# A change to a kernel

A Trainium2 kernel in raw Bass. Each change is traced through the code before it is run; then its result is given, and at the end why.

## The inputs

From the reference program:

~~~python
kernel_name = 'mk_cond_resid_d2_seqx_r8_dc9c1e'
~~~

The reference program's inputs, by name, type and shape:

~~~text
x: float32 [32, 128, 128]
cond_1024: float32 [32, 128]
L0_cond_Wxz: float32 [128, 128]
L0_cond_bxz: float32 [128]
L0_cond_Whz: float32 [128, 128]
L0_cond_bhz: float32 [128]
L0_cond_Wxr: float32 [128, 128]
L0_cond_bxr: float32 [128]
L0_cond_Whr: float32 [128, 128]
L0_cond_bhr: float32 [128]
L0_cond_Wxh: float32 [128, 128]
L0_cond_bxh: float32 [128]
L0_cond_Whh: float32 [128, 128]
L0_cond_bhh: float32 [128]
L0_cond_Whq: float32 [128, 128]
L0_cond_bhq: float32 [128]
L1_cond_router_w: float32 [8, 128]
L1_cond_router_t_w: float32 [8, 128]
L1_cond_router_bias: float32 [8]
L1_cond_sw1: float32 [256, 128]
L1_cond_sw3: float32 [256, 128]
L1_cond_sw2: float32 [128, 256]
L1_cond_rw1: float32 [8, 64, 128]
L1_cond_rw2: float32 [8, 128, 64]
~~~

## The kernel

This version passes the check below.

~~~python
from contextlib import ExitStack
import concourse.bass as bass
from concourse import mybir
F32 = mybir.dt.float32
BF16 = mybir.dt.bfloat16
F16 = mybir.dt.float16
U32 = mybir.dt.uint32
ALU = mybir.AluOpType
ACT = mybir.ActivationFunctionType
AX_X = mybir.AxisListType.X
P = 128
B, T, C, E = 32, 128, 128, 8
GS = 8
GT = GS * B
GROUPS = T // GS
TILES = GT // P
PAIR_BANK = (0, 1, 2, 2)
SHARED = 2
PAIRS = 4
WARM_UP = 20
TOP_STEP = 4
EPS = 1e-9
EULER = 2.718281828459045
W_Q = 0
W_SW1 = W_Q + C
W_SW3 = W_SW1 + SHARED * P
W_RW1 = W_SW3 + SHARED * P
W_SW2 = W_RW1 + PAIRS * P
W_RW2 = W_SW2 + SHARED * C
W_ROUTER = W_RW2 + PAIRS * C
W_ROUTER_T = W_ROUTER + E
W_END = W_ROUTER_T + E
S_COND = 0
S_BHQ = S_COND + P
S_RBIAS = S_BHQ + 1
S_IOTA = S_RBIAS + TILES * E
S_BIAS_IN = S_IOTA + TILES * E
S_BIAS_REC = S_BIAS_IN + 3
S_END = S_BIAS_REC + 3
R_KEPT, Z_KEPT, H_RESET, R_UPD, Z_UPD, RW_END = (P * i for i in range(6))
def gru_moe_program(nc: bass.Bass, x_t, w_in, w_rec, w_moe, small, selectors, identity, gate_of_rows, out_t):
    with ExitStack() as ctx:
        def sb(name, shape, dtype=F32):
            return ctx.enter_context(nc.sbuf_tensor(name, shape, dtype))
        def sem(name):
            return ctx.enter_context(nc.semaphore(name))
        def bank(name):
            return ctx.enter_context(nc.psum_tensor(name, [P, 512], F32))
        x_ring = sb("x_ring", [P, 2, GT])
        w_in_sb = sb("w_in_sb", [P, 3 * P])
        w_rec_sb = sb("w_rec_sb", [P, 3 * P])
        w_scaled = sb("w_scaled", [P, RW_END])
        w_rest = sb("w_rest", [P, RW_END])
        w_split = sb("w_split", [P, 3, RW_END], BF16)
        moe_w = sb("moe_w", [P, W_END])
        small_sb = sb("small_sb", [P, S_END])
        sel_sb = sb("sel_sb", [3 * E, PAIRS, P], BF16)
        ident = sb("ident", [P, P], BF16)
        bias_sum = sb("bias_sum", [P, 3])
        bias_rest = sb("bias_rest", [P, 3])
        bias_part = sb("bias_part", [P, 3, 3], BF16)
        bias_t = sb("bias_t", [9, P], BF16)
        gate_rows = sb("gate_rows", [9, 3, GT], BF16)
        zeros = sb("zeros", [P, GT], BF16)
        table_out = sb("table_out", [P, 1])
        tanh_r = sb("tanh_r", [P, B])
        tanh_z = sb("tanh_z", [P, B])
        cand = sb("cand", [P, B])
        reset = sb("reset", [P, B])
        reset_high = sb("reset_high", [P, B], F16)
        reset_low = sb("reset_low", [P, B], F16)
        kept = sb("kept", [P, B])
        kept_high = sb("kept_high", [P, B], F16)
        kept_low = sb("kept_low", [P, B], F16)
        upd = sb("upd", [P, B])
        upd_high = sb("upd_high", [P, B], F16)
        upd_low = sb("upd_low", [P, B], F16)
        g_hist = sb("g_hist", [P, 2, GT])
        x1 = sb("x1", [P, 2, GT])
        silu_tanh = sb("silu_tanh", [P, SHARED, GT])
        silu_a = sb("silu_a", [P, SHARED, GT])
        hid_s = sb("hid_s", [P, 2, SHARED, GT])
        gelu = sb("gelu", [P, PAIRS, GT])
        hid_r = sb("hid_r", [P, PAIRS, GT])
        out_sb = sb("out_sb", [P, 2, GT])
        t_bias = sb("t_bias", [P, TILES, E])
        euler = sb("euler", [P, TILES, E])
        unit = sb("unit", [P, TILES, E])
        epsilon = sb("epsilon", [P, TILES])
        neg_logit = sb("neg_logit", [P, TILES, E])
        exp_neg = sb("exp_neg", [P, TILES, E])
        one_plus = sb("one_plus", [P, TILES, E])
        score = sb("score", [P, TILES, E])
        sel_score = sb("sel_score", [P, TILES, E])
        top8 = sb("top8", [P, TILES, 8])
        top8_at = sb("top8_at", [P, TILES, 8], U32)
        first = sb("first", [P, TILES, E])
        second = sb("second", [P, TILES, E])
        mask = sb("mask", [P, TILES, E])
        chosen = sb("chosen", [P, TILES, E])
        denom = sb("denom", [P, TILES])
        denom_eps = sb("denom_eps", [P, TILES])
        inverse = sb("inverse", [P, TILES])
        gate_scale = sb("gate_scale", [P, TILES])
        even_gate = sb("even_gate", [P, TILES])
        by_score = sb("by_score", [P, TILES, E])
        by_half = sb("by_half", [P, TILES, E])
        combine = sb("combine", [P, TILES, E])
        comb_rest = sb("comb_rest", [P, TILES, E])
        comb_parts = sb("comb_parts", [P, TILES, 3, E], BF16)
        comb_t = sb("comb_t", [3 * E, GT], BF16)
        bank_r, bank_z, bank_h = bank("bank_r"), bank("bank_z"), bank("bank_h")
        work = [bank("work0"), bank("work1"), bank("work2")]
        bank_o = bank("bank_o")
        bank_m = bank("bank_m")
        y_ps = bank_m[:, 0:GT]
        score_ps = bank_m[:, GT:GT + TILES * E]
        bias_ps = bank_m[0:9, 384:384 + P // 2].bitcast(BF16)
        comb_ps = bank_m[0:3 * E, 384:384 + GT // 2].bitcast(BF16)
        small_loaded, w_in_loaded, w_rec_loaded, moe_loaded = sem("small_loaded"), sem("w_in_loaded"), sem("w_rec_loaded"), sem("moe_loaded")
        x_loaded, out_free = [sem("x_loaded0"), sem("x_loaded1")], [sem("out_free0"), sem("out_free1")]
        setup_step, zeroed, bias_split, bias_turned, bias_ready = sem("setup_step"), sem("zeroed"), sem("bias_split"), sem("bias_turned"), sem("bias_ready")
        w_reset_ready, w_gates_ready = sem("w_reset_ready"), sem("w_gates_ready")
        g_init, tb_ps_done, table_ready, moe_scaled = sem("g_init"), sem("tb_ps_done"), sem("table_ready"), sem("moe_scaled")
        r_pre, z_pre, h_pre = sem("r_pre"), sem("z_pre"), sem("h_pre")
        r_ready, z_ready, cand_ready = sem("r_ready"), sem("z_ready"), sem("cand_ready")
        reset_ready, kept_ready, upd_ready = sem("reset_ready"), sem("kept_ready"), sem("upd_ready")
        g_done = sem("g_done")
        y_done, scores_done, comb_t_done = sem("y_done"), sem("scores_done"), sem("comb_t_done")
        silu_pre, gelu_pre, out_done = sem("silu_pre"), sem("gelu_pre"), sem("out_done")
        silu_tanh_done, gelu_done, comb_copied = sem("silu_tanh_done"), sem("gelu_done"), sem("comb_copied")
        x1_done, silu_a_done, hid_s_done, hid_r_done = sem("x1_done"), sem("silu_a_done"), sem("hid_s_done"), sem("hid_r_done")
        final_done, late_gates_done = sem("final_done"), sem("late_gates_done")
        neg_done, score_done, top_done, top_at_done = sem("neg_done"), sem("score_done"), sem("top_done"), sem("top_at_done")
        picked_done, denom_done, inverse_done, scale_done = sem("picked_done"), sem("denom_done"), sem("inverse_done"), sem("scale_done")
        exp_done, one_plus_done, sel_done = sem("exp_done"), sem("one_plus_done"), sem("sel_done")
        constants_set, mask_done, denom_eps_done = sem("constants_set"), sem("mask_done"), sem("denom_eps_done")
        gated_done, combine_done, comb_rest_done, parts_done = sem("gated_done"), sem("combine_done"), sem("comb_rest_done"), sem("parts_done")
        def top_half(t):
            return t.bitcast(BF16)[:, 1::2]
        def over_groups(eng, group):
            group(0, 0, 0)
            group(1, 1, 1)
            with eng.Fori(1, GROUPS // 2 - 1) as pair:
                group(pair * 2, 0, None)
                group(pair * 2 + 1, 1, None)
            group(GROUPS - 2, 0, GROUPS - 2)
            group(GROUPS - 1, 1, GROUPS - 1)
        def has_next(at):
            return at is None or at < GROUPS - 1
        def has_a(at):
            return at is None or at >= 1
        def has_b(at):
            return at is None or at >= 2
        def late_hidden(pair):
            return (bank_r, bank_z)[pair // 2][:, pair % 2 * GT:(pair % 2 + 1) * GT]
        def late_gate(pair):
            return (work[0], work[1], work[2], bank_h)[pair][:, 0:GT]
        block = ctx.enter_context(nc.Block())
        @block.sync
        def _(sp):
            for half in out_free:
                sp.sem_inc(half, 16)
            sp.dma_start(x_ring[:, 0, :], x_t[:, 0:GT]).then_inc(x_loaded[0], 16)
            sp.dma_start(w_in_sb[:, :], w_in).then_inc(w_in_loaded, 16)
            sp.dma_start(x_ring[:, 1, :], x_t[:, GT:2 * GT]).then_inc(x_loaded[1], 16)
            sp.dma_start(moe_w[:, :], w_moe).then_inc(moe_loaded, 16)
            sp.dma_start(sel_sb[:, :, :], selectors).then_inc(moe_loaded, 16)
            def store(k, parity):
                sp.wait_ge(final_done, k - 1)
                sp.dma_start(out_t[:, bass.ds((k - 2) * GT, GT)], out_sb[:, parity, :]).then_inc(out_free[parity], 16)
            def group(k, parity, at):
                if has_a(at) and has_next(at):
                    sp.wait_ge(x1_done, k)
                    sp.dma_start(x_ring[:, 1 - parity, :],
                                 x_t[:, bass.ds((k + 1) * GT, GT)]).then_inc(x_loaded[1 - parity], 16)
                if has_b(at):
                    store(k, parity)
            over_groups(sp, group)
            store(GROUPS, 0)
            store(GROUPS + 1, 1)
            for half in out_free:
                sp.wait_ge(half, 16 + 16 * GROUPS // 2)
        @block.tensor
        def _(pe):
            def recur(dst, col, weights, data, part):
                for m in range(3 - part):
                    last = pe.matmul(dst[:, col:col + B], w_split[:, m, weights:weights + P], data,
                                     start=False, stop=True, skip_group_check=True)
                return last
            def project(dst, gate, parity):
                pe.matmul(dst[:, 0:GT], w_in_sb[:, gate * P:(gate + 1) * P], x_ring[:, parity, :],
                          start=True, stop=True, skip_group_check=True)
                pe.matmul(dst[:, 0:GT], bias_t[:, :], gate_rows[:, gate, :],
                          start=False, stop=True, skip_group_check=True)
            def keep_warm(n):
                for _ in range(n):
                    pe.matmul(bank_o[:, 0:GT], zeros[:, 0:P], zeros[:, :], start=True, stop=True)
            def weights(col, width=P):
                return moe_w[:, col:col + width]
            def read_out(k, a):
                pe.wait_ge(g_done, k * GS)
                if not (type(k) is int and k == 1):
                    pe.wait_ge(comb_copied, k - 1)
                pe.matmul(y_ps, weights(W_Q), g_hist[:, a, :], start=True, stop=True).then_inc(y_done, 1)
            def router(k, a, tile):
                if tile == 0:
                    pe.wait_ge(x1_done, k)
                mm = pe.matmul(score_ps[:, tile * E:(tile + 1) * E], x1[:, a, tile * P:(tile + 1) * P],
                               weights(W_ROUTER, E), start=True, stop=True)
                if tile == TILES - 1:
                    mm.then_inc(scores_done, 1)
            def shared_hidden(k, a, chunk, with_b):
                if with_b:
                    pe.wait_ge(hid_r_done, (k - 2) * PAIRS + chunk + 1)
                dst = work[chunk]
                pe.matmul(dst[:, 0:GT], weights(W_SW1 + chunk * P), x1[:, a, :], start=True, stop=True)
                pe.matmul(dst[:, GT:2 * GT], weights(W_SW3 + chunk * P), x1[:, a, :],
                          start=True, stop=True).then_inc(silu_pre, 1)
            def routed_hidden(k, b, pair):
                if pair == 0:
                    pe.wait_ge(comb_copied, k - 1)
                    pe.wait_ge(hid_s_done, (k - 1) * SHARED)
                elif pair == 3:
                    pe.wait_ge(hid_r_done, (k - 2) * PAIRS + 3)
                dst = work[PAIR_BANK[pair]]
                pe.matmul(dst[:, GT:2 * GT], sel_sb[:, pair, :], comb_t[:, :], start=True, stop=True)
                pe.matmul(dst[:, 0:GT], weights(W_RW1 + pair * P), x1[:, b, :],
                          start=True, stop=True).then_inc(gelu_pre, 1)
            def out_shared(k, b, chunk):
                pe.matmul(bank_o[:, 0:GT], weights(W_SW2 + chunk * C), hid_s[:, b, chunk, :],
                          start=(chunk == 0), stop=False)
            def out_routed(k, pair):
                pe.wait_ge(hid_r_done, (k - 2) * PAIRS + pair + 1)
                mm = pe.matmul(bank_o[:, 0:GT], weights(W_RW2 + pair * C), hid_r[:, pair, :],
                               start=False, stop=(pair == PAIRS - 1))
                if pair == PAIRS - 1:
                    mm.then_inc(out_done, 1)
            def turn_gates(k):
                pe.wait_ge(parts_done, k)
                for tile in range(TILES):
                    mm = pe.transpose(comb_ps[:, tile * P:(tile + 1) * P],
                                      comb_parts[:, tile, :, :].rearrange("p m e -> p (m e)"), ident[:, :])
                mm.then_inc(comb_t_done, 1)
            pe.wait_ge(zeroed, 1)
            keep_warm(WARM_UP)
            pe.wait_ge(bias_split, 1)
            pe.transpose(bias_ps, bias_part[:, :, :].rearrange("p m g -> p (m g)"), ident[:, :]).then_inc(bias_turned, 1)
            pe.wait_ge(x_loaded[0], 16)
            pe.wait_ge(w_in_loaded, 16)
            pe.wait_ge(w_rec_loaded, 16)
            pe.wait_ge(bias_ready, 1)
            cond = small_sb[:, S_COND:S_COND + B]
            project(bank_r, 0, 0)
            pe.matmul(bank_r[:, 0:B], w_rec_sb[:, 0:P], cond,
                      start=False, stop=True, skip_group_check=True).then_inc(r_pre, 1)
            project(bank_z, 1, 0)
            pe.matmul(bank_z[:, 0:B], w_rec_sb[:, P:2 * P], cond,
                      start=False, stop=True, skip_group_check=True).then_inc(z_pre, 1)
            project(bank_h, 2, 0)
            pe.wait_ge(w_reset_ready, 1)
            def group(k, parity, at):
                a, b = 1 - parity, parity
                def fill(slot):
                    if has_a(at):
                        if slot == (0, 0):
                            read_out(k, a)
                        if slot == (1, 0):
                            router(k, a, 0)
                        if slot == (1, 1):
                            router(k, a, 1)
                        if slot in ((2, 1), (3, 1)):
                            shared_hidden(k, a, slot[0] - 2, has_b(at))
                    if has_b(at):
                        pair = {(0, 1): 0, (1, 1): 1, (2, 0): 2, (4, 1): 3}.get(slot)
                        if pair is not None:
                            routed_hidden(k, b, pair)
                        chunk = {(0, 1): 0, (3, 0): 1}.get(slot)
                        if chunk is not None:
                            out_shared(k, b, chunk)
                        pair = {(4, 0): 0, (5, 0): 1, (5, 1): 2, (6, 0): 3}.get(slot)
                        if pair is not None:
                            out_routed(k, pair)
                    elif at is not None:
                        keep_warm(2 if has_a(at) else 3)
                    if has_a(at) and slot == (7, 1):
                        turn_gates(k)
                for s in range(GS):
                    nxt = ((s + 1) % GS) * B
                    for part, data in enumerate((reset_high, reset_low)):
                        pe.wait_ge(reset_ready, (k * GS + s) * 3 + 2 * part + 1)
                        mm = recur(bank_h, s * B, H_RESET, data[:, :], part)
                    mm.then_inc(h_pre, 1)
                    if at == 0 and s == 0:
                        pe.wait_ge(w_gates_ready, 1)
                    if at == 0 and s == GS // 2:
                        pe.wait_ge(moe_scaled, 1)
                        pe.matmul(score_ps[:, 0:E], small_sb[:, S_COND:S_COND + P], weights(W_ROUTER_T, E),
                                  start=True, stop=True).then_inc(tb_ps_done, 1)
                    fill((s, 0))
                    if has_next(at) and s == GS - 1:
                        pe.wait_ge(z_ready, k * GS + GS)
                        project(bank_z, 1, 1 - parity)
                    if has_next(at) or s < GS - 1:
                        pe.wait_ge(kept_ready, (k * GS + s) * 3 + 3)
                        for dst, w in ((bank_r, R_KEPT), (bank_z, Z_KEPT)):
                            for part, data in enumerate((kept_high, kept_low)):
                                recur(dst, nxt, w, data[:, :], part)
                        parts = (upd_high, upd_low)
                        for part, data in enumerate(parts):
                            pe.wait_ge(upd_ready, (k * GS + s) * 3 + 2 * part + 1)
                            mm = recur(bank_r, nxt, R_UPD, data[:, :], part)
                        mm.then_inc(r_pre, 1)
                        for part, data in enumerate(parts):
                            mm = recur(bank_z, nxt, Z_UPD, data[:, :], part)
                        mm.then_inc(z_pre, 1)
                    if has_next(at) and s == GS - 2:
                        pe.wait_ge(x_loaded[1 - parity], x_count(k, parity))
                        pe.wait_ge(r_ready, k * GS + GS)
                        project(bank_r, 0, 1 - parity)
                    if has_next(at) and s == GS - 1:
                        pe.wait_ge(cand_ready, k * GS + GS)
                        project(bank_h, 2, 1 - parity)
                    fill((s, 1))
            def x_count(k, parity):
                return (k + 1 - (1 - parity)) * 8 + 16
            over_groups(pe, group)
            k, a, b = GROUPS, 1, 0
            read_out(k, a)
            routed_hidden(k, b, 0)
            pe.wait_ge(final_done, k - 2)
            out_shared(k, b, 0)
            router(k, a, 0)
            router(k, a, 1)
            routed_hidden(k, b, 1)
            routed_hidden(k, b, 2)
            out_shared(k, b, 1)
            shared_hidden(k, a, 0, True)
            shared_hidden(k, a, 1, True)
            out_routed(k, 0)
            out_routed(k, 1)
            routed_hidden(k, b, 3)
            out_routed(k, 2)
            out_routed(k, 3)
            for pair in range(PAIRS):
                mm = pe.matmul(late_hidden(pair), weights(W_RW1 + pair * P), x1[:, a, :], start=True, stop=True)
                if pair % 2:
                    mm.then_inc(gelu_pre, 2)
            pe.wait_ge(final_done, k - 1)
            pe.wait_ge(hid_s_done, k * SHARED)
            out_shared(k + 1, a, 0)
            out_shared(k + 1, a, 1)
            turn_gates(k)
            pe.wait_ge(comb_copied, k)
            for pair in range(PAIRS):
                pe.matmul(late_gate(pair), sel_sb[:, pair, :], comb_t[:, :], start=True, stop=True).then_inc(late_gates_done, 1)
            for pair in range(PAIRS):
                out_routed(k + 1, pair)
        @block.scalar
        def _(act):
            act.dma_start(small_sb[:, :], small).then_inc(small_loaded, 16)
            act.dma_start(ident[:, :], identity).then_inc(small_loaded, 16)
            act.dma_start(w_rec_sb[:, :], w_rec).then_inc(w_rec_loaded, 16)
            act.dma_start(gate_rows[:, :, :], gate_of_rows).then_inc(small_loaded, 16)
            act.wait_ge(zeroed, 1)
            act.activation(table_out[:, :], zeros[:, 0:1], ACT.Gelu).then_inc(table_ready, 1)
            def silu_gate(k, chunk):
                act.wait_ge(silu_pre, (k - 1) * SHARED + chunk + 1)
                act.activation(silu_tanh[:, chunk, :], work[chunk][:, 0:GT], ACT.Tanh, scale=0.5).then_inc(silu_tanh_done, 1)
            def gelu_of(k, pair, src):
                act.wait_ge(gelu_pre, (k - 2) * PAIRS + pair + 1)
                act.activation(gelu[:, pair, :], src, ACT.Gelu).then_inc(gelu_done, 1)
            def keep_gates(k):
                act.wait_ge(comb_t_done, k - 1)
                act.activation(comb_t[:, :], comb_ps, ACT.Copy).then_inc(comb_copied, 1)
            def group(k, parity, at):
                for s in range(GS):
                    col = s * B
                    act.wait_ge(r_pre, k * GS + s + 1)
                    act.activation(tanh_r[:, :], bank_r[:, col:col + B], ACT.Tanh, scale=0.5).then_inc(r_ready, 1)
                    act.wait_ge(z_pre, k * GS + s + 1)
                    act.activation(tanh_z[:, :], bank_z[:, col:col + B], ACT.Tanh, scale=0.5).then_inc(z_ready, 1)
                    if s == 0 and has_b(at):
                        keep_gates(k)
                    act.wait_ge(h_pre, k * GS + s + 1)
                    act.activation(cand[:, :], bank_h[:, col:col + B], ACT.Tanh).then_inc(cand_ready, 1)
                    if has_a(at) and s in (3, 4):
                        silu_gate(k, s - 3)
                    if has_b(at):
                        for pair in {1: (0,), 2: (1, 2), 5: (3,)}.get(s, ()):
                            gelu_of(k, pair, work[PAIR_BANK[pair]][:, 0:GT])
            over_groups(act, group)
            k = GROUPS
            keep_gates(k)
            for pair in range(3):
                gelu_of(k, pair, work[PAIR_BANK[pair]][:, 0:GT])
            for chunk in range(SHARED):
                silu_gate(k, chunk)
            gelu_of(k, 3, work[PAIR_BANK[3]][:, 0:GT])
            for pair in range(PAIRS):
                gelu_of(k + 1, pair, late_hidden(pair))
            keep_gates(k + 1)
        @block.vector
        def _(dve):
            done = [0]
            def then(ins):
                done[0] += 1
                ins.then_inc(setup_step, 1)
                dve.wait_ge(setup_step, done[0])
            dve.memset(zeros[:, :], 0.0).then_inc(zeroed, 1)
            dve.wait_ge(small_loaded, 48)
            then(dve.tensor_tensor(bias_sum[:, :], small_sb[:, S_BIAS_IN:S_BIAS_REC], small_sb[:, S_BIAS_REC:S_END], ALU.add))
            then(dve.tensor_copy(bias_part[:, 0, :], bias_sum[:, :]))
            then(dve.tensor_tensor(bias_rest[:, :], bias_sum[:, :], bias_part[:, 0, :], ALU.subtract))
            then(dve.tensor_copy(bias_part[:, 1, :], bias_rest[:, :]))
            dve.tensor_tensor(bias_part[:, 2, :], bias_rest[:, :], bias_part[:, 1, :], ALU.subtract).then_inc(bias_split, 1)
            dve.tensor_scalar(g_hist[:, 1, GT - B:GT], small_sb[:, S_COND:S_COND + B], 2.0, None, ALU.mult).then_inc(g_init, 1)
            dve.wait_ge(bias_turned, 1)
            dve.tensor_copy(bias_t[:, :], bias_ps).then_inc(bias_ready, 1)
            def split_weights(lo, hi):
                then(dve.tensor_copy(w_split[:, 0, lo:hi], w_scaled[:, lo:hi]))
                then(dve.tensor_tensor(w_rest[:, lo:hi], w_scaled[:, lo:hi], w_split[:, 0, lo:hi], ALU.subtract))
                then(dve.tensor_copy(w_split[:, 1, lo:hi], w_rest[:, lo:hi]))
                return dve.tensor_tensor(w_split[:, 2, lo:hi], w_rest[:, lo:hi], w_split[:, 1, lo:hi], ALU.subtract)
            def scale_weights(dst, src, n, factor):
                return dve.tensor_scalar(w_scaled[:, dst:dst + n * P], w_rec_sb[:, src:src + n * P], factor, None, ALU.mult)
            dve.wait_ge(w_rec_loaded, 16)
            then(scale_weights(H_RESET, 2 * P, 1, 0.25))
            split_weights(H_RESET, H_RESET + P).then_inc(w_reset_ready, 1)
            def gates_setup():
                scale_weights(R_KEPT, 0, 2, 0.25)
                then(scale_weights(R_UPD, 0, 2, -0.5))
                split_weights(R_KEPT, H_RESET)
                split_weights(R_UPD, RW_END).then_inc(w_gates_ready, 1)
            def experts_setup():
                dve.wait_ge(moe_loaded, 32)
                then(dve.tensor_scalar(moe_w[:, W_Q:W_Q + C], moe_w[:, W_Q:W_Q + C], 0.5, None, ALU.mult))
                dve.tensor_scalar(moe_w[:, W_SW2:W_RW2], moe_w[:, W_SW2:W_RW2], 0.5, None, ALU.mult).then_inc(moe_scaled, 1)
            def keep_cond_scores():
                dve.wait_ge(tb_ps_done, 1)
                for tile in range(TILES):
                    ins = dve.tensor_copy(t_bias[:, tile, :], score_ps[:, 0:E])
                then(ins)
            def residual(k, a):
                dve.wait_ge(y_done, k)
                dve.scalar_tensor_tensor(out=x1[:, a, :], in0=y_ps, scalar=small_sb[:, S_BHQ:S_BHQ + 1],
                                         in1=x_ring[:, a, :], op0=ALU.add, op1=ALU.add).then_inc(x1_done, 1)
            def negate_logits(k):
                dve.wait_ge(scores_done, k)
                dve.scalar_tensor_tensor(out=neg_logit[:, :, :], in0=score_ps.rearrange("p (t e) -> p t e", e=E), scalar=-1.0,
                                         in1=t_bias[:, :, :], op0=ALU.mult, op1=ALU.subtract).then_inc(neg_done, 1)
            def sigmoid_scores(k):
                dve.wait_ge(one_plus_done, k)
                dve.reciprocal(score[:, :, :], one_plus[:, :, :]).then_inc(score_done, 1)
            def sort_scores():
                for tile in range(TILES):
                    ins = dve.max(top8[:, tile, :], sel_score[:, tile, :])
                ins.then_inc(top_done, 1)
            def sorted_experts():
                for tile in range(TILES):
                    ins = dve.max_index(top8_at[:, tile, :], top8[:, tile, :], sel_score[:, tile, :])
                ins.then_inc(top_at_done, 1)
            def pick_two(k):
                dve.wait_ge(top_at_done, k)
                iota = small_sb[:, S_IOTA:S_BIAS_IN].rearrange("p (t e) -> p t e", e=E)
                for n, pick in enumerate((first, second)):
                    ins = dve.tensor_tensor(pick[:, :, :], iota, top8_at[:, :, n:n + 1].broadcast_to([P, TILES, E]), ALU.is_equal)
                ins.then_inc(picked_done, 1)
            def sum_chosen(k):
                dve.wait_ge(mask_done, k)
                for tile in range(TILES):
                    ins = dve.tensor_tensor_reduce(chosen[:, tile, :], mask[:, tile, :], score[:, tile, :], 1.0, 0.0,
                                                   ALU.mult, ALU.add, denom[:, tile:tile + 1])
                ins.then_inc(denom_done, 1)
            def invert_sum(k):
                dve.wait_ge(denom_eps_done, k)
                dve.reciprocal(inverse[:, :], denom_eps[:, :]).then_inc(inverse_done, 1)
                dve.tensor_scalar(even_gate[:, :], denom[:, :], EPS, 0.5, ALU.is_le, ALU.mult)
            def scale_gates(k):
                dve.wait_ge(inverse_done, k)
                dve.scalar_tensor_tensor(out=gate_scale[:, :], in0=denom[:, :], scalar=EPS,
                                         in1=inverse[:, :], op0=ALU.is_gt, op1=ALU.mult).then_inc(scale_done, 1)
            def silu_first(k, chunk):
                dve.wait_ge(silu_tanh_done, (k - 1) * SHARED + chunk + 1)
                dve.scalar_tensor_tensor(out=silu_a[:, chunk, :], in0=silu_tanh[:, chunk, :], scalar=1.0,
                                         in1=work[chunk][:, 0:GT], op0=ALU.add, op1=ALU.mult).then_inc(silu_a_done, 1)
            def silu_second(k, a, chunk):
                dve.wait_ge(silu_a_done, (k - 1) * SHARED + chunk + 1)
                dve.tensor_tensor(hid_s[:, a, chunk, :], silu_a[:, chunk, :],
                                  work[chunk][:, GT:2 * GT], ALU.mult).then_inc(hid_s_done, 1)
            def gate_hidden(k, pair, gate):
                dve.wait_ge(gelu_done, (k - 2) * PAIRS + pair + 1)
                dve.tensor_tensor(hid_r[:, pair, :], gelu[:, pair, :], gate, ALU.mult).then_inc(hid_r_done, 1)
            def finish(k, b):
                dve.wait_ge(out_done, k - 1)
                dve.wait_ge(out_free[b], (k - b) * 8)
                dve.scalar_tensor_tensor(out=out_sb[:, b, :], in0=bank_o[:, 0:GT], scalar=1.0 / 3.0,
                                         in1=x1[:, b, :], op0=ALU.mult, op1=ALU.add).then_inc(final_done, 1)
            def group(k, parity, at):
                a, b = 1 - parity, parity
                def fill(slot):
                    pair = {(1, 1): 0, (2, 1): 1, (3, 0): 2, (5, 1): 3}.get(slot)
                    if has_b(at) and pair is not None:
                        gate_hidden(k, pair, work[PAIR_BANK[pair]][:, GT:2 * GT])
                    if has_a(at):
                        if slot == (0, 1):
                            residual(k, a)
                        if slot == (2, 0):
                            negate_logits(k)
                        if slot == (3, 1):
                            sigmoid_scores(k)
                            silu_first(k, 0)
                        if slot == (TOP_STEP, 0):
                            sort_scores()
                        if slot == (4, 1):
                            dve.wait_ge(top_done, k)
                            silu_first(k, 1)
                            sorted_experts()
                        if slot == (5, 0):
                            pick_two(k)
                        if slot == (5, 1):
                            sum_chosen(k)
                        if slot == (6, 0):
                            invert_sum(k)
                        if slot == (6, 1):
                            scale_gates(k)
                            silu_second(k, a, 1)
                        if slot == (7, 0):
                            silu_second(k, a, 0)
                    if has_b(at) and slot == (7, 1):
                        finish(k, b)
                for s in range(GS):
                    t = k * GS + s
                    before = g_hist[:, parity, (s - 1) * B:s * B] if s else g_hist[:, 1 - parity, GT - B:GT]
                    if at == 0 and s == 0:
                        dve.wait_ge(g_init, 1)
                    else:
                        dve.wait_ge(g_done, t)
                    dve.wait_ge(r_ready, t + 1)
                    for out in (reset_high, reset):
                        dve.scalar_tensor_tensor(out=out[:, :], in0=tanh_r[:, :], scalar=1.0, in1=before,
                                                 op0=ALU.add, op1=ALU.mult).then_inc(reset_ready, 1)
                    dve.wait_ge(z_ready, t + 1)
                    dve.scalar_tensor_tensor(out=kept_high[:, :], in0=tanh_z[:, :], scalar=1.0, in1=before,
                                             op0=ALU.add, op1=ALU.mult).then_inc(kept_ready, 1)
                    dve.wait_ge(reset_ready, t * 3 + 2)
                    dve.tensor_tensor(reset_low[:, :], reset[:, :], reset_high[:, :], ALU.subtract).then_inc(reset_ready, 1)
                    dve.scalar_tensor_tensor(out=kept[:, :], in0=tanh_z[:, :], scalar=1.0, in1=before,
                                             op0=ALU.add, op1=ALU.mult).then_inc(kept_ready, 1)
                    if has_a(at) and s == TOP_STEP:
                        dve.wait_ge(sel_done, k)
                    dve.wait_ge(kept_ready, t * 3 + 2)
                    dve.tensor_tensor(kept_low[:, :], kept[:, :], kept_high[:, :], ALU.subtract).then_inc(kept_ready, 1)
                    fill((s, 0))
                    dve.wait_ge(cand_ready, t + 1)
                    for out in (upd_high, upd):
                        dve.scalar_tensor_tensor(out=out[:, :], in0=tanh_z[:, :], scalar=1.0, in1=cand[:, :],
                                                 op0=ALU.subtract, op1=ALU.mult).then_inc(upd_ready, 1)
                    dve.wait_ge(upd_ready, t * 3 + 2)
                    dve.tensor_tensor(upd_low[:, :], upd[:, :], upd_high[:, :], ALU.subtract).then_inc(upd_ready, 1)
                    dve.scalar_tensor_tensor(out=g_hist[:, parity, s * B:(s + 1) * B], in0=kept[:, :], scalar=0.5,
                                             in1=upd[:, :], op0=ALU.mult, op1=ALU.subtract).then_inc(g_done, 1)
                    if at == 0 and s == 0:
                        gates_setup()
                    if at == 0 and s == GS // 4:
                        experts_setup()
                    if at == 0 and s == GS - 2:
                        keep_cond_scores()
                    fill((s, 1))
            over_groups(dve, group)
            k, a, b = GROUPS, 1, 0
            dve.wait_ge(final_done, k - 2)
            residual(k, a)
            gate_hidden(k, 0, work[PAIR_BANK[0]][:, GT:2 * GT])
            negate_logits(k)
            for pair in (1, 2):
                gate_hidden(k, pair, work[PAIR_BANK[pair]][:, GT:2 * GT])
            for chunk in range(SHARED):
                silu_first(k, chunk)
            for chunk in range(SHARED):
                silu_second(k, a, chunk)
            gate_hidden(k, 3, work[PAIR_BANK[3]][:, GT:2 * GT])
            finish(k, b)
            sigmoid_scores(k)
            dve.wait_ge(sel_done, k)
            sort_scores()
            dve.wait_ge(top_done, k)
            sorted_experts()
            pick_two(k)
            sum_chosen(k)
            invert_sum(k)
            scale_gates(k)
            for pair in range(PAIRS):
                dve.wait_ge(late_gates_done, pair + 1)
                gate_hidden(k + 1, pair, late_gate(pair))
            finish(k + 1, a)
        @block.gpsimd
        def _(pool):
            pool.memset(euler[:, :, :], EULER)
            pool.memset(unit[:, :, :], 1.0)
            pool.memset(epsilon[:, :], EPS).then_inc(constants_set, 1)
            pool.wait_ge(constants_set, 1)
            def group(k, parity, at):
                if not has_a(at):
                    return
                route(k)
            def route(k):
                pool.wait_ge(neg_done, k)
                pool.tensor_tensor(exp_neg[:, :, :], euler[:, :, :], neg_logit[:, :, :], ALU.pow).then_inc(exp_done, 1)
                pool.wait_ge(exp_done, k)
                pool.tensor_tensor(one_plus[:, :, :], exp_neg[:, :, :], unit[:, :, :], ALU.add).then_inc(one_plus_done, 1)
                pool.wait_ge(score_done, k)
                rbias = small_sb[:, S_RBIAS:S_IOTA].rearrange("p (t e) -> p t e", e=E)
                pool.tensor_tensor(sel_score[:, :, :], score[:, :, :], rbias, ALU.add).then_inc(sel_done, 1)
                pool.wait_ge(picked_done, k)
                pool.tensor_tensor(mask[:, :, :], first[:, :, :], second[:, :, :], ALU.add).then_inc(mask_done, 1)
                pool.wait_ge(denom_done, k)
                pool.tensor_tensor(denom_eps[:, :], denom[:, :], epsilon[:, :], ALU.add).then_inc(denom_eps_done, 1)
                pool.wait_ge(scale_done, k)
                for out, data, scale in ((by_score, chosen, gate_scale), (by_half, mask, even_gate)):
                    pool.tensor_tensor(out[:, :, :], data[:, :, :],
                                       scale[:, :].rearrange("p (t e) -> p t e", e=1).broadcast_to([P, TILES, E]),
                                       ALU.mult).then_inc(gated_done, 1)
                pool.wait_ge(gated_done, k * 2)
                pool.tensor_tensor(combine[:, :, :], by_score[:, :, :], by_half[:, :, :], ALU.add).then_inc(combine_done, 1)
                pool.wait_ge(combine_done, k)
                def top(t):
                    return t[:, :, :].bitcast(BF16)[:, :, 1::2]
                pool.tensor_tensor(comb_rest[:, :, :], combine[:, :, :], top(combine), ALU.subtract).then_inc(comb_rest_done, 1)
                pool.tensor_copy(comb_parts[:, :, 0, :], top(combine))
                pool.wait_ge(comb_rest_done, k)
                pool.tensor_tensor(comb_parts[:, :, 2, :], comb_rest[:, :, :], top(comb_rest), ALU.subtract)
                pool.tensor_copy(comb_parts[:, :, 1, :], top(comb_rest)).then_inc(parts_done, 1)
            over_groups(pool, group)
            route(GROUPS)
def kernel(x, cond_1024, L0_cond_Wxz, L0_cond_bxz, L0_cond_Whz, L0_cond_bhz, L0_cond_Wxr, L0_cond_bxr, L0_cond_Whr,
           L0_cond_bhr, L0_cond_Wxh, L0_cond_bxh, L0_cond_Whh, L0_cond_bhh, L0_cond_Whq, L0_cond_bhq,
           L1_cond_router_w, L1_cond_router_t_w, L1_cond_router_bias, L1_cond_sw1, L1_cond_sw3, L1_cond_sw2,
           L1_cond_rw1, L1_cond_rw2):
    import ml_dtypes
    import numpy as np
    import concourse.bacc as _bacc
    from concourse.bass_utils import run_bass_kernel_spmd as _run
    def arr(a):
        return np.asarray(a)
    def side_by_side(*parts):
        return np.ascontiguousarray(np.concatenate(parts, axis=1))
    rw1 = arr(L1_cond_rw1).reshape(E * 64, C).T
    sw2 = arr(L1_cond_sw2).T.reshape(SHARED, P, C).transpose(1, 0, 2).reshape(P, SHARED * C)
    rw2 = arr(L1_cond_rw2).transpose(0, 2, 1).reshape(PAIRS, P, C).transpose(1, 0, 2).reshape(P, PAIRS * C)
    iota = np.tile(np.arange(E, dtype=np.float32), (P, TILES))
    chunk_of = np.arange(P) // 64
    select = np.zeros((3, E, PAIRS, P), ml_dtypes.bfloat16)
    for pair in range(PAIRS):
        for e in range(2):
            select[:, 2 * pair + e, pair, chunk_of == e] = 1
    arrays = {
        "x_t": np.ascontiguousarray(arr(x).transpose(2, 1, 0).reshape(C, T * B)),
        "w_in": side_by_side(arr(L0_cond_Wxr).T, arr(L0_cond_Wxz).T, arr(L0_cond_Wxh).T),
        "w_rec": side_by_side(arr(L0_cond_Whr).T, arr(L0_cond_Whz).T, arr(L0_cond_Whh).T),
        "w_moe": side_by_side(arr(L0_cond_Whq).T, arr(L1_cond_sw1).T, arr(L1_cond_sw3).T, rw1, sw2, rw2,
                              arr(L1_cond_router_w).T, arr(L1_cond_router_t_w).T),
        "small": side_by_side(np.tile(arr(cond_1024).T, (1, P // B)), arr(L0_cond_bhq)[:, None],
                              np.tile(arr(L1_cond_router_bias), (P, TILES)), iota,
                              np.stack([arr(L0_cond_bxr), arr(L0_cond_bxz), arr(L0_cond_bxh)], axis=1),
                              np.stack([arr(L0_cond_bhr), arr(L0_cond_bhz), arr(L0_cond_bhh)], axis=1)),
        "selectors": select.reshape(3 * E, PAIRS, P),
        "identity": np.eye(P, dtype=ml_dtypes.bfloat16),
        "gate_of_rows": np.repeat(np.tile(np.eye(3, dtype=ml_dtypes.bfloat16), (3, 1))[:, :, None], GT, axis=2),
    }
    nc = _bacc.Bacc("TRN2", target_bir_lowering=False, num_devices=1)
    args = [nc.dram_tensor(name, a.shape, mybir.dt.from_np(a.dtype), kind="ExternalInput").ap()
            for name, a in arrays.items()]
    out_t = nc.dram_tensor("out_t", (C, T * B), F32, kind="ExternalOutput").ap()
    gru_moe_program(nc, *args, out_t)
    result = _run(nc, [arrays], core_ids=[0])
    return np.ascontiguousarray(np.asarray(result.results[0]["out_t"]).reshape(C, T, B).transpose(2, 1, 0))
~~~

## The check

Each version is built for the chip and then run in the instruction-level simulator with its race detector on. The run must end, and the outputs must be finite and agree with the reference within bounds. A version can fail by a data race, a semaphore race, a deadlock, NaN or inf, wrong values, a read of memory that it has not written, or a refusal by the build. The simulator fills memory that was never written with NaN and refuses most reads of bytes that still belong to an earlier tile.

## Change 1, to the kernel above

~~~diff
--- before.py
+++ after.py
@@ -184,6 +184,11 @@
         @block.tensor
         def _(pe):
             def recur(dst, col, weights, data, part):
+                if weights in (H_RESET, R_UPD, Z_UPD):
+                    if part == 0: return
+                    src = {H_RESET: reset, R_UPD: upd, Z_UPD: upd}[weights]
+                    return pe.matmul(dst[:, col:col + B], w_scaled[:, weights:weights + P], src[:, :],
+                                     start=False, stop=True, skip_group_check=True)
                 for m in range(3 - part):
                     last = pe.matmul(dst[:, col:col + B], w_split[:, m, weights:weights + P], data,
                                      start=False, stop=True, skip_group_check=True)
@@ -288,7 +293,7 @@
                 for s in range(GS):
                     nxt = ((s + 1) % GS) * B
                     for part, data in enumerate((reset_high, reset_low)):
-                        pe.wait_ge(reset_ready, (k * GS + s) * 3 + 2 * part + 1)
+                        pe.wait_ge(reset_ready, (k * GS + s) * 3 + 1)
                         mm = recur(bank_h, s * B, H_RESET, data[:, :], part)
                     mm.then_inc(h_pre, 1)
                     if at == 0 and s == 0:
@@ -308,7 +313,7 @@
                                 recur(dst, nxt, w, data[:, :], part)
                         parts = (upd_high, upd_low)
                         for part, data in enumerate(parts):
-                            pe.wait_ge(upd_ready, (k * GS + s) * 3 + 2 * part + 1)
+                            pe.wait_ge(upd_ready, (k * GS + s) * 3 + 1)
                             mm = recur(bank_r, nxt, R_UPD, data[:, :], part)
                         mm.then_inc(r_pre, 1)
                         for part, data in enumerate(parts):
@@ -537,7 +542,7 @@
                     else:
                         dve.wait_ge(g_done, t)
                     dve.wait_ge(r_ready, t + 1)
-                    for out in (reset_high, reset):
+                    for out in (reset, reset_high):
                         dve.scalar_tensor_tensor(out=out[:, :], in0=tanh_r[:, :], scalar=1.0, in1=before,
                                                  op0=ALU.add, op1=ALU.mult).then_inc(reset_ready, 1)
                     dve.wait_ge(z_ready, t + 1)
@@ -553,7 +558,7 @@
                     dve.tensor_tensor(kept_low[:, :], kept[:, :], kept_high[:, :], ALU.subtract).then_inc(kept_ready, 1)
                     fill((s, 0))
                     dve.wait_ge(cand_ready, t + 1)
-                    for out in (upd_high, upd):
+                    for out in (upd, upd_high):
                         dve.scalar_tensor_tensor(out=out[:, :], in0=tanh_z[:, :], scalar=1.0, in1=cand[:, :],
                                                  op0=ALU.subtract, op1=ALU.mult).then_inc(upd_ready, 1)
                     dve.wait_ge(upd_ready, t * 3 + 2)
~~~

### Trace

1. The hunks in order.
- `recur`: for `weights in (H_RESET, R_UPD, Z_UPD)`, part 0 returns None. Part 1 issues one fp32 matmul from `w_scaled[:, weights:weights+P]` with `reset` or `upd`, into `bank_h`, `bank_r` or `bank_z`.
- The reset wait on the PE becomes `t*3+1` for both parts, on `reset_ready`.
- The update wait on the PE becomes `t*3+1` for both parts, on `upd_ready`.
- The DVE writes `reset` first and `reset_high` second.
- The DVE writes `upd` first and `upd_high` second.

2. Does `recur` return something that takes `.then_inc`? The loop is `for part, data in enumerate((reset_high, reset_low))`. Part 0 sets `mm = None` and part 1 sets `mm` to the matmul. `mm.then_inc(h_pre, 1)` stands after the loop, so `mm` is the matmul. The R_UPD and Z_UPD loops end on part 1 as well. The kept weights R_KEPT = 0 and Z_KEPT = 128 are not in the tuple (256, 384, 512), so they take the old path. `P * i for i in range(6)` gives H_RESET=256, R_UPD=384, Z_UPD=512, all distinct, so the dict keys are sound. `reset` and `upd` are names of the enclosing function, bound before the block. `recur` has no local of either name. This closes.

3. Operand legality. `w_scaled` is F32 [128, 640], so `w_scaled[:, 256:384]` is 128x128 fp32. `reset` is F32 [128, 32]. Both operands are fp32, as in `pe.matmul(bank_r[:, 0:B], w_rec_sb[:, 0:P], cond, ...)`, which mixes fp32 weights with fp32 data into the same kind of bank. The output is fp32 in PSUM, 32 columns. The two dtypes match, so no dtype rule is newly met. fp32 precision is that of the projections.

4. Who writes `w_scaled`, and is the PE ordered after it? For H_RESET: `then(scale_weights(H_RESET, 2 * P, 1, 0.25))` writes columns 256..383, and DVE waits on `setup_step`. `split_weights(...).then_inc(w_reset_ready, 1)` follows. The PE does `pe.wait_ge(w_reset_ready, 1)` before the groups. The scale completed before DVE passed its wait, and the final split instruction comes after it, so the read is ordered.

For R_UPD and Z_UPD: `scale_weights(R_KEPT, 0, 2, 0.25)`, then `then(scale_weights(R_UPD, 0, 2, -0.5))` writes columns 384..639, waited for. `w_gates_ready` comes later from the last split, and the PE waits on it at `at == 0 and s == 0`, before the first R_UPD use. Ordered. No later write to `w_scaled` exists, so there is no WAR on it.

5. Scale factors: is the fp32 weight the same number as the split? `w_split[0]+[1]+[2]` approximates `w_scaled` to about 24 bits, and `reset_high + reset_low` approximates `reset`. The single product equals the old sum to rounding. R_UPD has -0.5 and upd = (tanh_z-1)*cand, unchanged. Values hold.

6. Is the wait value right for the new write order? Per step `t` the DVE increments `reset_ready` three times: `reset` (t*3+1), `reset_high` (t*3+2), `reset_low` (t*3+3). At t=0 the PE waits for 1. Can `reset_high` supply that 1 before `reset` completes? Both increments come from DVE instructions, and the Trainium skill says the VectorE queue is strict FIFO, so the first increment belongs to the first instruction. At t=1 the wait is 4; values 1 to 3 belong to step 0. Does step 0's `reset_low` increment precede step 1's first? It is an earlier DVE instruction, so yes. At t=127 the wait is 382. The count still rises 3 per step. The same holds for `upd_ready`: `upd` gives t*3+1, `upd_high` +2, `upd_low` +3.

7. DVE's own reads. `dve.wait_ge(reset_ready, t*3+2)` precedes `reset_low = reset - reset_high`; both writes are complete at +2. `dve.wait_ge(upd_ready, t*3+2)` precedes `upd_low` and the `g_hist` write reading `upd` and `kept`. `kept` was covered by `kept_ready` at t*3+2. Closed.

8. WAR: the next step overwrites `reset` while the PE may still read it? The read of `reset` at step t is the matmul that increments `h_pre` to t+1. ACT waits `h_pre >= t+1` before `cand`, and increments `cand_ready`; DVE waits `cand_ready >= t+1` before `upd`, long before step t+1's `reset`. Closed.

For `upd`: step t's readers are the R_UPD matmul (increments `r_pre`) and the Z_UPD matmul (increments `z_pre`). DVE rewrites `upd` at t+1 after `z_ready >= t+2`. That needs ACT's tanh_z at t+1, which waits `z_pre >= t+2`. Initially `z_pre` is 1 from the preamble, and step t's increments bring it to t+2. So the Z_UPD read is complete; the R_UPD read precedes it in PE order, where matmuls complete in program order. Closed.

9. WAR for the high and low buffers of `reset` and `upd`, now no longer read by the PE. `reset_high` at step t+1 overwrites what `reset_low` of step t read on DVE. Is that finished? Formerly the PE's wait at t*3+3 supplied this. Now DVE at step t+1 waits `g_done >= t+1`, whose increment comes from the `g_hist` write, later in the same FIFO queue. DVE instructions complete in order, and `g_done` also follows DVE's pass of `upd_ready >= t*3+2`. For a detector that credits same-engine completion, `reset_low`(t) precedes. `upd_low`(t) directly precedes the `g_hist` write, whose completion is waited on before step t+1. Closed.

`reset_low`(t) against `reset_low`(t+1) is write after write on one engine, likewise after the `g_done` wait. The write of `reset` at t+1 overwriting the bytes `reset_low`(t) reads is covered by the same wait.

10. Did another access lean on the removed PE waits `t*3+3`? The PE formerly waited for `upd_low` before part 1 of R_UPD. What follows it: `project(bank_r...)` at s=6 waits `r_ready`; `project(bank_h)` waits `cand_ready`; `read_out` waits `g_done >= k*GS`. In `fill` slots, `bank_m` is shared by y, scores and transposed gates. `router(k,a,0)` writes `score_ps` after `x1_done`. From k=2 on, the previous DVE read of `score_ps`, `negate_logits(k-1)`, ran at (2,0) of the prior group, and `x1_done` k follows it. `read_out` writing `bank_m` at (0,0) waits `g_done` = k*GS and `comb_copied` k-1. For k=1 that leaves `keep_cond_scores` reading `score_ps` at t=6, before `g_done` 8. Closed.

`shared_hidden(k, a, 0)` at slot (2,1) writes `work[0]`: at has_b it waits `hid_r_done` for pair 0; pair 0 is ordered after `hid_s` by routed_hidden's `hid_s_done` wait. At k=1 nothing earlier used `work`. Pair 1 uses `work[1]` at (1,1) with that wait behind it. Group k=1 `keep_warm` writes `bank_o` alone.

`out_shared(k, b, 0)` at (0,1) starts a new group in `bank_o`, read by `finish` at (7,1) of the prior group on DVE. `finish(k-1)` is issued after `g_done` = k*GS, so `g_done` does not cover it. At (0,1) the PE has passed `reset_ready` t*3+1 for t=k*GS; `reset` of that step is a DVE instruction after `finish`, so its completion implies `finish` complete in the FIFO. Ordered, and (0,1) also follows `kept_ready` and `upd_ready` at t*3+1.

`turn_gates(k)` at (7,1) writes `comb_ps` in `bank_m`, after `parts_done` k. The other users are DVE's `residual` and `negate_logits`, long past. Closed.

11. PSUM banks under time shift. `bank_h` at column s*B is written while ACT reads an earlier column? ACT's `cand` at t-1 completes before `cand_ready`, which gates `upd`(t-1) and hence `reset`(t). R_UPD into `bank_r` at `nxt` versus ACT's tanh_r read at t: `reset`(t) needed `r_ready`. Z_UPD into `bank_z`: `kept_ready` t*3+3 needed `z_ready` t+1. All ordered. Accumulate: `start=False` on bits set by `project`; unchanged.

12. Deadlock: no wait is higher than before, with the same increments. Nothing waits for an increment that the PE ceased to give, since `h_pre`, `r_pre` and `z_pre` still rise once per step.

13. The riskiest new access is the PE's read of `upd` against the DVE's rewrite. It is closed by `dve.wait_ge(z_ready, t + 1)` with `mm.then_inc(z_pre, 1)` on the last Z_UPD matmul. No fault was found; the forecast is that the version ends with values inside the bounds. The remaining risk is the detector's view of same-engine order.

Verdict before the run: it passes the check (chance of passing: 87 in 100).

### Result

The version failed with a data race.

~~~text
RaceCondition: Single-core race (core 0)
WRITE(tanh_z) without proper synchronization with prior op READ(tanh_z) which is DVE instruction #41, but this WRITE is only synchronized with DVE instructions through #40.
Prior Instruction I-2063 : DVE TensorScalarPtr out=[dt.float16@upd_high_set:[[32, 128], [1, 32]]] in=[dt.float32@tanh_z_set:[[32, 128], [1, 32]], 1, dt.float32@cand_set:[[32, 128], [1, 32]]] op0=AluOpType.subtract reverse0=False op1=AluOpType.mult reverse1=False apply_transpose=False is_tensor_scalar_addr=False is_scalar_tensor_tensor=True is_tensor_tensor_scan=False negate_second_output=False  update:S[upd_ready]++1
Current Instruction I-1550 : ACT Activation wait:S[z_pre]>=3 out=[dt.float32@tanh_z_set:[[32, 128], [1, 32]]] in=[dt.float32@bank_z_set+64:[[512, 128], [1, 32]], 0, 0.5, 0] func=ActivationFunctionType.Tanh  update:S[z_ready]++1
~~~

## Trying a fix

The message says that ACT's write of `tanh_z`, behind `z_pre` >= 3, is ordered only after DVE instruction #40, while #41, the `upd_high` write, still reads `tanh_z`. The wait of 3 belongs to t=2, since ACT waits for t+1, so the reader is step 1's. Change 1 writes `upd` first (count 3*1+1 = 4) and `upd_high` second (5). The PE now waits only for 4 before both R_UPD and Z_UPD, and its last Z_UPD matmul raises `z_pre` to 3. The old wait for 6 covered both readers. The lowered `upd_ready` wait set the fault off. `z_pre` must again imply count t*3+2. A wait between the two products supplies it and leaves R_UPD at +1. The reset side needs none: `kept_ready` at t*3+3 follows `reset_high` before `r_pre` rises.

~~~diff
--- before.py
+++ after.py
@@ -317,4 +317,5 @@
                             mm = recur(bank_r, nxt, R_UPD, data[:, :], part)
                         mm.then_inc(r_pre, 1)
+                        pe.wait_ge(upd_ready, (k * GS + s) * 3 + 2)
                         for part, data in enumerate(parts):
                             mm = recur(bank_z, nxt, Z_UPD, data[:, :], part)
~~~

The last Z_UPD matmul now follows `upd_high`, so `z_pre` orders ACT's next `tanh_z` write after its last DVE reader. The DVE already waits for t*3+2 itself, and both increments need nothing later from the PE, so no deadlock arises. The third increment follows the counted two in DVE order. `cand` is covered by the next step's `reset_ready`. What remains is a hidden race elsewhere or a value outside the bounds; both look unlikely. Chance of passing: 90 in 100.

The patched version passed the check.

The run confirms that ordering `z_pre` after `upd_high` removes the race, and the check found no second fault; the patched version was not run on a chip. The patch cures the fault. Z_UPD gives up its start at the first `upd_ready` increment, while R_UPD keeps it. ACT could instead wait for `upd_ready` at (t-1)*3+2 before writing `tanh_z` of step t; that was not run.

## Why change 1 failed

The rule, from the message, is that an overwrite must be ordered after every earlier read, even a read whose result no longer matters. Before the change, the PE's wait for t*3+3 (`upd_low`, issued after DVE's own t*3+2 wait) protected `tanh_z`. At t=0 the PE's `w_gates_ready` wait, whose increment follows `upd_high` on the DVE, covers the same gap.

On a chip (not run) nothing orders the pair in the failing version, but a torn `upd_high` feeds only `upd_low`, which the changed PE no longer reads, so the outputs stay unaffected.

The trace in hindsight. Step 8 followed `z_pre` and `z_ready` but asked only about rewriting `reset` and `upd`, the PE's new operands. Step 10 asked which accesses leaned on the removed t*3+3 waits and listed mostly PSUM banks, never ACT's rewrite of `tanh_z`. No step listed the readers of `in0=tanh_z[:, :]`. Step 12 weighed the lower waits for deadlock alone, which does not settle order, and step 13 named the rewrite of `upd` as the riskiest access.

Step 10 also names only DVE's `residual` and `negate_logits` as the other users of `bank_m` before `turn_gates(k)`, and leaves out ACT's read of `comb_ps` in `keep_gates(k)`. That read is ordered all the same: from k=2 on, `read_out` waits for `comb_copied` at k-1, and at k=1 no gates have been turned yet.

To carry over. When a wait is lowered to an earlier increment of the same chain, list every input of the producers after that increment, and check that whatever overwrites those inputs is still ordered after those reads, even if their outputs are dead.
